# A change to a kernel

A Trainium2 kernel in raw Bass. Each change is traced through the code before it is run; then its result is given, and at the end why.

## The inputs

From the reference program:

~~~python
kernel_name = 'mk_prb_d1_jaxref_r8_3e673c'
~~~

The reference program's inputs, by name, type and shape:

~~~text
L0_attn_x: float32 [8, 512, 128]
L0_attn_ln_g: float32 [128]
L0_attn_ln_b: float32 [128]
L0_attn_combine_w: float32 [128, 256]
L0_attn_combine_b: float32 [128]
L0_attn_f_in_w: float32 [512, 128]
L0_attn_f_conv_w: float32 [256, 4]
L0_attn_f_conv_b: float32 [256]
L0_attn_f_x_w: float32 [40, 256]
L0_attn_f_dt_w: float32 [256, 8]
L0_attn_f_dt_b: float32 [256]
L0_attn_f_A_log: float32 [256, 16]
L0_attn_f_D: float32 [256]
L0_attn_f_out_w: float32 [128, 256]
L0_attn_b_in_w: float32 [512, 128]
L0_attn_b_conv_w: float32 [256, 4]
L0_attn_b_conv_b: float32 [256]
L0_attn_b_x_w: float32 [40, 256]
L0_attn_b_dt_w: float32 [256, 8]
L0_attn_b_dt_b: float32 [256]
L0_attn_b_A_log: float32 [256, 16]
L0_attn_b_D: float32 [256]
L0_attn_b_out_w: float32 [128, 256]
L0_ffn_router_w: float32 [8, 128]
L0_ffn_gate_w: float32 [8, 352, 128]
L0_ffn_up_w: float32 [8, 352, 128]
L0_ffn_down_w: float32 [8, 128, 352]
~~~

## The kernel

This version passes the check below. Parts that the changes do not touch are left out, as marked.

~~~python
import concourse.bass as bass
from concourse import mybir
from contextlib import ExitStack
F32 = mybir.dt.float32
I32 = mybir.dt.int32
U32 = mybir.dt.uint32
ALU = mybir.AluOpType
ACT = mybir.ActivationFunctionType
AX_X = mybir.AxisListType.X
P = 128
NB, L, H = 8, 512, 128
KB = L // P
NBLK = NB * KB
DI, DS, DR, NTAP = 256, 16, 8, 4
NDBC = DR + 2 * DS
G, DD = 4, 32
R = DS // G
J = DI // DD
RH = 2
NSTEP = J * R // RH
UNITS = 2 * NB
E, IF, IFP = 8, 352, 384
NCH = IFP // P
NTILE = NBLK + E - 1
EPS = 1e-5
LAST = UNITS * NSTEP
NP = 3
NA, NH = 4, 8
LEAD = 3
SUM_LAG = 2
LATE = 2
NW = 3
C_ON_DVE = (LAST - 5, LAST - 3, LAST - 1)
C_ID, C_TRI, C_SEL, C_IOTA, C_THR, C_NOTFIRST, C_TILE = 0, 128, 256, 288, 296, 328, 584
C_END = C_TILE + NTILE
NCOL = 14
def front_step(v, k):
    s0 = NSTEP * (v - 1)
    return s0 + k if s0 or k > 8 else max(0, (k + 8) // 2)
def fronts(m, k):
    return [v for v in range(1, UNITS) if front_step(v, k) == m]
def ln_step(c, part):
    return (0, 1, 3, 5)[part] if c == 1 else 1 + 6 * (c - 2) + (0, 4, 9, 12)[part]
def norms(m, part):
    return [c for c in range(1, NB) if ln_step(c, part) == m]
R0 = ln_step(NB - 1, 3) + 2
F0 = R0 + 24
G0 = F0 + 3 * NTILE + 11
def tiles_at(m, k):
    n, off = divmod(m - F0 - k, 3)
    return [n] if off == 0 and 0 <= n < NTILE else []
def gather_step(b):
    return G0 + 4 * b if b >= NB - LATE else max(G0 + 4 * b, NSTEP * (2 * b + 2) + 10)
def gathers(m, k):
    return [b for b in range(NB) if gather_step(b) + k == m]
def late_step(b):
    return NSTEP * (2 * b + 2) + (7 if b < NB - 1 else 1)
# ... lines 58 to 64 stand in the diff
    return s // 4, (s // 2) % 2, s % 2
def c_on_pool(m):
    return m + 1 - sum(x <= m for x in C_ON_DVE)
def c_on_dve(m):
    return sum(x <= m for x in C_ON_DVE)
def mamba_moe_kernel(nc, x, in_wT, conv_wT, x_wT, dt_wT, A_log, out_w, comb_wT, comb_b,
                     col_vectors, router_wT, gate_up, down, consts, out):
    ctx = ExitStack()
    with ctx:
        def sb(name, shape, dt=F32):
            return ctx.enter_context(nc.sbuf_tensor(name, shape, dt))
        def sem(name):
            return ctx.enter_context(nc.semaphore(name))
# ... lines 78 to 81 left out
        xn_d = dram("xn_scratch", (NBLK * P, H))
        xn2_d = dram("xn2_scratch", (NBLK * P, H))
        base_d = dram("base_scratch", (NBLK * P, H))
        attn_d = dram("attn_scratch", (NBLK * P, H))
        sorted_d = dram("sorted_tokens", (NTILE * P, H))
        ffn_d = dram("sorted_ffn", (NTILE * P, H))
        delta_d = dram("delta_scratch", (2, DD, J, L))
        du_d = dram("du_scratch", (2, DD, J, L))
        dbc_d = dram("dbc_scratch", (2, NDBC, L))
        def by_batch(t, b):
            return t.rearrange("(b k p) h -> b p k h", b=NB, p=P)[b]
        cst = sb("cst", [P, C_END])
        ones = sb("ones", [P, P])
        neg_half = sb("neg_half", [P, KB])
        w_in = sb("w_in", [P, 2, NTAP + 1, DI])
        w_x = sb("w_x", [P, 2, 2, NDBC])
        w_dt = sb("w_dt", [DR, 2, DI])
        diag_D = sb("diag_D", [P, 2, 2, P])
        w_out = sb("w_out", [P, 2, 2, H])
        cols = sb("cols", [P, 16])
        A_sb = sb("A_sb", [P, 2, J, R])
        rw = sb("rw", [P, E])
        comb_bias = sb("comb_bias", [1, H])
        xn = sb("xn", [P, KB, H])
        xn2 = sb("xn2", [P, KB, H])
        stats = sb("stats", [P, KB, 6])
        moments = sb("moments", [P, KB, 2])
        moments2 = sb("moments2", [P, KB, 2])
        rstd = sb("rstd", [P, KB])
        rstd2 = sb("rstd2", [P, KB])
        xnT = sb("xnT", [P, L])
        xn2_in = sb("xn2_in", [P, KB, H])
        xpad = sb("xpad", [P, 2, L + 6])
        xi = sb("xi", [P, 2, 2, L])
        tmpA = sb("tmpA", [P, 2, L])
        tmpB = sb("tmpB", [P, 2, L])
        du = tmpB
        zs = sb("zs", [P, 2, 2, L])
        dbc = sb("dbc", [NDBC, L])
        delta_rep = sb("delta_rep", [P, NP, 2, L])
        du_rep = sb("du_rep", [P, NP, 2, L])
        B_rep = sb("B_rep", [P, 2, R, L])
        C_rep = sb("C_rep", [P, 2, R, L])
        dA = sb("dA", [P, NA, RH * L + 1])
        hs = sb("hs", [P, NH, RH * L])
        yg = sb("yg", [P, 2, 2, L])
        base_in = sb("base_in", [P, KB, H])
        gu_w = sb("gu_w", [P, NW, 2, IFP])
        dn_w = sb("dn_w", [P, NW, NCH, H])
        xs = sb("xs", [P, 2, H])
        xsT = sb("xsT", [P, 2, P])
        th_f = sb("th_f", [P, 2, IFP])
        act_f = sb("act_f", [P, 2, IFP])
        ys = sb("ys", [P, 2, H])
        fin = (sb("fin", [P, KB, H]), xn)
        attn_in = sb("attn_in", [P, 2, KB, H])
        xin = attn_in
        logits = sb("logits", [P, NBLK, E])
        pos_u = sb("pos_u", [P, NBLK], U32)
        ej_i = sb("ej_i", [P, NTILE], I32)
        small = sb("small", [P, 64])
        def bank(name):
# ... lines 144 to 151 stand in the diff
        cwb = delta_rep[:, :, :, :].rearrange("p a b c -> p (a b c)")[:, 0:2 * NTAP * DI].rearrange(
            "p (d k c) -> p d k c", d=2, k=NTAP)
        inw_t = du_rep[:, :, :, :].rearrange("p a b c -> p (a b c)")[:, 0:2 * 2 * DI].rearrange(
            "p (d c) -> p d c", d=2)
        outw_t = hs[:, 0, 0:2 * DI].rearrange("p (d c) -> p d c", d=2)
        combw_t = hs[:, 1, 0:2 * H].rearrange("p (d o) -> p d o", d=2)
# ... lines 158 to 161 left out
        def scratch(i, n=NBLK * E):
            return gu_w[:, i // 3, :, :].rearrange("p a b -> p (a b)")[:, (i % 3) * 256:(i % 3) * 256 + n]
# ... lines 164 to 171 left out
        in_pair = sems("in_pair", NP)
# ... lines 173 to 176 left out
        in_expert = sems("in_expert", NW)
# ... lines 178 to 182 left out
        pe_first, pe_D, pe_y, pe_out = sem("pe_first"), sem("pe_D"), sem("pe_y"), sem("pe_out")
        pe_route, pe_xs, pe_gate, pe_up, pe_down = sem("pe_route"), sem("pe_xs"), sem("pe_gate"), sem("pe_up"), sem("pe_down")
        act_xnT, act_logits, act_xpad = sem("act_xnT"), sem("act_logits"), sem("act_xpad")
        act_th, act_thz, act_dbc, act_dt = sem("act_th"), sem("act_thz"), sem("act_dbc"), sem("act_dt")
        act_exp, act_log, act_A, act_decay = sem("act_exp"), sem("act_log"), sem("act_A"), sem("act_decay")
        act_first, act_thf, act_xsT, act_ys = sem("act_first"), sem("act_thf"), sem("act_xsT"), sem("act_ys")
        dve_const, dve_win, dve_cbias, dve_diag, dve_wout = sem("dve_const"), sem("dve_win"), sem("dve_cbias"), sem("dve_diag"), sem("dve_wout")
        dve_norm, dve_xn, dve_xn2 = sem("dve_norm"), sem("dve_xn"), sem("dve_xn2")
        dve_xi, dve_zs, dve_delta, dve_du, dve_first = sem("dve_xi"), sem("dve_zs"), sem("dve_delta"), sem("dve_du"), sem("dve_first")
        dve_mult, dve_scan, dve_C, dve_gated = sem("dve_mult"), sem("dve_scan"), sem("dve_C"), sem("dve_gated")
        dve_sum, dve_route, dve_half, dve_acted = sem("dve_sum"), sem("dve_route"), sem("dve_half"), sem("dve_acted")
# ... lines 194 to 196 left out
        N_PREFIX = 6
# ... lines 198 to 212 left out
        def wait_pair(e, q):
            if q == 0:
                e.wait_ge(act_first, 2)
                e.wait_ge(dve_first, 2)
            else:
                e.wait_ge(in_pair[q % NP], 32 * ((q - 1) // NP + 1 if q % NP else q // NP))
        def sync_program(e):
            e.dma_start(xin[:, 0, :, :], by_batch(x, 0)).then_inc(in_x[0], 16)
            e.dma_start(cwb.rearrange("p d k c -> p (d k c)"),
                        conv_wT.unsqueeze(0).broadcast_to([P, 2 * NTAP * DI])).then_inc(in_front, 16)
# ... lines 223 to 225 left out
            def store_norm(c):
                e.wait_ge(dve_xn, c + 1)
                e.dma_start(by_batch(xn_d, c), xn[:, :, :]).then_inc(out_xn, 16)
# ... lines 229 to 233 left out
            def store_dbc(v):
                e.wait_ge(act_dbc, v + 1)
                if v >= 2:
                    e.wait_ge(in_bc[v % 2], 32 * (v // 2))
                e.dma_start(dbc_d[v % 2], dbc[:, :]).then_inc(out_dbc, 16)
            def load_bc(v):
# ... lines 240 to 246 stand in the diff
                                dbc_d[k, row:row + DS, :].rearrange("(g r) t -> g (r t)", g=G)
                                .unsqueeze(1).broadcast_to([G, DD, R * L])).then_inc(in_bc[k], 16)
            def store_delta(v):
# ... lines 250 to 260 left out
            def load_pair(v, p):
                k, q = v % 2, 4 * v + p
                e.wait_ge(out_delta[p // 2], 32 * (v + 1))
                if q >= NP:
                    e.wait_ge(dve_scan, 4 * (q - NP) + 4)
                if q == 1:
                    e.wait_ge(dve_win, 4)
                for dst, src in ((delta_rep, delta_d), (du_rep, du_d)):
                    e.dma_start(dst[:, q % NP, :, :].rearrange("p j t -> p (j t)"),
                                src[k, :, 2 * p:2 * p + 2, :].rearrange("e j t -> e (j t)")
                                .unsqueeze(0).broadcast_to([G, DD, 2 * L])).then_inc(in_pair[q % NP], 16)
# ... lines 272 to 279 left out
            for n in range(0, NTILE, KB):
                w = min(KB, NTILE - n)
                e.dma_start(flat[:, n:n + w, :],
                            act_f[:, :, :].rearrange("p a c -> p (a c)")[:, 0:w * H].rearrange(
                                "p (n h) -> p n h", h=H)).then_inc(out_clear, 16)
            for m in range(STEPS):
                u, s = divmod(m, NSTEP)
# ... lines 287 to 294 left out
                for v in fronts(m, 12):
                    load_pair(v, 1)
                if s == 0 and u < UNITS:
# ... lines 298 to 306 stand in the diff
                for v in fronts(m, 10):
                    load_pair(v, 0)
                if s == 5 and u % 2 == 0 and u + 2 < UNITS:
# ... lines 310 to 314 left out
                if s == NSTEP - 2 and u % 2 == 1:
# ... lines 316 to 319 left out
                    e.dma_start(base_in[:, :, :], by_batch(base_d, b)).then_inc(in_base, 16)
                for b in range(NB):
                    if out_step(b, 5) == m:
                        e.wait_ge(dve_sum, b + 1)
                        dst = out if b >= NB - LATE else attn_d
                        e.dma_start(by_batch(dst, b), base_in[:, :, :]).then_inc(out_attn, 16)
                for c in range(NB):
# ... lines 327 to 332 left out
                for n in tiles_at(m, 0):
                    w = n % NW
# ... lines 335 to 338 left out
                    if n >= 2:
                        e.wait_ge(pe_xs, n - 1)
                    e.dma_start(xs[:, n % 2, :], sorted_d[n * P:(n + 1) * P, :]).then_inc(in_xs[n % 2], 16)
                    if n >= NW:
                        e.wait_ge(pe_down, n - NW + 1)
                    for dst, src in ((gu_w[:, w, :, :].rearrange("p a c -> p (a c)"), gate_up),
# ... lines 345 to 351 stand in the diff
                    if b < NB - LATE:
                        e.wait_ge(dve_fin, b + 1)
                        e.dma_start(by_batch(out, b), fin[b % 2][:, :, :]).then_inc(out_fin[b % 2], 16)
                for b in gathers(m, 0):
                    if b < NB - LATE:
# ... lines 357 to 362 left out
            e.wait_ge(out_attn, 16 * NB)
            for k in range(2):
                e.wait_ge(out_fin[k], 16 * (NB - LATE) // 2)
        def tensor_program(e):
            def turn_xn(c):
                e.wait_ge(dve_xn, c + 1)
# ... lines 369 to 392 stand in the diff
                    i = e.transpose(FB[0][:, k * P:(k + 1) * P], src[:, k, :], ident)
                i.then_inc(pe_x_turned, 1)
            def in_proj(v, h, part):
                b, d = divmod(v, 2)
                if part == 0:
# ... lines 398 to 403 stand in the diff
                    at = k if d == 0 else 2 * (NTAP - 1) - k
                    i = e.matmul(FB[1 - h][:, :], w_in[:, d, k, h * P:(h + 1) * P], xpad[:, b % 2, at:at + L],
                                 start=(k == 0), stop=(k == NTAP - 1))
                if part:
                    i.then_inc(pe_in, 1)
            def z_proj(v, h):
                b, d = divmod(v, 2)
                e.wait_ge(act_th, 2 * v + h + 1)
                e.matmul(FB[1 - h][:, :], w_in[:, d, NTAP, h * P:(h + 1) * P], xpad[:, b % 2, 3:3 + L],
                         start=True, stop=True).then_inc(pe_z, 1)
            def x_proj(v):
                d = v % 2
# ... lines 416 to 451 stand in the diff
                i = 2 * u + h
                if i == 0:
                    e.wait_ge(dve_diag, 4)
                if i >= 2:
                    e.wait_ge(dve_gated, i - 1)
                e.matmul(Y[h][:, :], diag_D[:, u % 2, h, :], xi[:, u % 2, h, :],
                         start=True, stop=False, skip_group_check=True).then_inc(pe_D, 1)
            def sum_states(u, s):
                p, rh, jj = place(s)
                m, h = NSTEP * u + s, p // 2
                wait_c(e, m)
                for r in range(RH):
                    for w in range(2):
                        c = (2 * p + w) % 4
                        i = e.matmul(Y[h][c * DD:(c + 1) * DD, :], sel, hs[:, (m - 1 + w) % NH, r * L:(r + 1) * L],
                                     start=False, stop=(rh == 1 and r == RH - 1), skip_group_check=True)
# ... lines 468 to 492 stand in the diff
            in_proj(0, 0, 0)
            in_proj(0, 0, 1)
            in_proj(0, 1, 0)
# ... lines 496 to 501 left out
            for m in range(STEPS):
                u, s = divmod(m, NSTEP)
                for c in norms(m, 2):
# ... lines 505 to 514 stand in the diff
                for v in fronts(m, -5):
                    in_proj(v, 1, 0)
                    z_proj(v, 0)
                for v in fronts(m, -3):
# ... lines 519 to 524 stand in the diff
                for b in range(NB):
                    if out_step(b, 4) == m:
                        bias_mm(b)
                    for q in range(4):
                        if out_step(b, q) == m:
# ... lines 530 to 571 stand in the diff
                        skip_mm(u2, s2 // 8)
                    sum_states(u2, s2)
        def scalar_program(e):
            e.dma_start(w_x[:, :, :, :], x_wT).then_inc(in_rest, 16)
            e.dma_start(w_dt[:, :, :], dt_wT).then_inc(in_rest, 16)
            e.dma_start(A_sb[:, :, :, :], A_log).then_inc(in_rest, 16)
            e.dma_start(outw_t, out_w).then_inc(in_rest, 16)
            e.dma_start(combw_t, comb_wT).then_inc(in_rest, 16)
            e.dma_start(rw[:, :], router_wT).then_inc(in_rest, 16)
# ... lines 581 to 591 stand in the diff
                    e.wait_ge(dve_const, 4)
                    e.wait_ge(in_front, 64)
                if b >= 2:
                    e.wait_ge(pe_z, 2 * (2 * b - 3) + 2)
                e.activation(xpad[:, b % 2, 3:3 + L], FB[0][:, :], ACT.Identity,
                             scale=cols[:, 12:13], bias=cols[:, 13:14]).then_inc(act_xpad, 1)
            def xi_act(v, h):
# ... lines 599 to 603 left out
                e.activation(tmpA[:, h, :], FB[1 - h][:, :], ACT.Identity, bias=conv_bias(v % 2, h))
                e.activation(tmpB[:, h, :], FB[1 - h][:, :], ACT.Tanh, bias=conv_bias(v % 2, h)).then_inc(act_th, 1)
            def z_act(v, h):
                e.wait_ge(pe_z, 2 * v + h + 1)
                e.wait_ge(dve_xi, 2 * v + h + 1)
                e.activation(tmpB[:, h, :], FB[1 - h][:, :], ACT.Tanh).then_inc(act_thz, 1)
            def dbc_out(v):
                e.wait_ge(pe_dbc, v + 1)
# ... lines 612 to 618 stand in the diff
                    e.wait_ge(dve_zs, 2 * v + h + 1)
                    e.activation(tmpA[:, h, :], FB[1 - h][:, :], ACT.Relu, bias=dt_bias(v % 2, h))
                    e.activation(tmpB[:, h, :], FB[1 - h][:, :], ACT.Abs, bias=dt_bias(v % 2, h)).then_inc(act_dt, 1)
                e.wait_ge(act_dt, 2 * v + 2)
# ... lines 623 to 626 left out
            def decay(m):
                u, s = divmod(m, NSTEP)
                p, rh, jj = place(s)
# ... lines 630 to 635 left out
                if m >= NA:
                    e.wait_ge(dve_scan, m - NA + 1)
                src = delta_rep[:, q % NP, jj, 1:L] if d == 0 else delta_rep[:, q % NP, jj, 0:L - 1]
                for r in range(RH):
                    i = e.activation(dA[:, m % NA, r * L + 1:(r + 1) * L], src, ACT.Exp,
                                     scale=A_sb[:, d, 2 * p + jj, RH * rh + r:RH * rh + r + 1])
# ... lines 642 to 655 left out
            for j in range(2):
                e.wait_ge(pe_first, j + 1)
                e.copy(delta_rep[:, 0, j, :], (GB, UB)[j][:, :]).then_inc(act_first, 1)
            for m in range(LEAD):
                decay(m)
            for m in range(STEPS):
                if m + LEAD < LAST:
                    decay(m + LEAD)
                for c in norms(m, 2):
# ... lines 665 to 671 stand in the diff
                    xi_act(v, 0)
                for v in fronts(m, -3):
                    xi_act(v, 1)
                for v in fronts(m, 0):
# ... lines 676 to 694 stand in the diff
                        e.wait_ge(dve_acted, n - 1)
                    e.activation(th_f[:, n % 2, :], GB[:, 0:IFP], ACT.Tanh, scale=0.5).then_inc(act_thf, 1)
        def vector_program(e):
            def moments_of(src, mom, r, i):
                for k in range(KB):
# ... lines 700 to 702 left out
                for k in range(KB):
# ... lines 704 to 706 left out
                e.tensor_scalar(r[:, :], mom[:, :, 1], EPS, None, ALU.add).then_inc(dve_norm, 1)
            def normalize(dst, src, mom, r, done):
                for k in range(KB):
                    o = e.tensor_scalar(dst[:, k, :], src[:, k, :], mom[:, k, 0:1], r[:, k:k + 1],
                                        ALU.subtract, ALU.mult)
                o.then_inc(done, 1)
# ... lines 713 to 717 left out
            def ln_second(c):
# ... lines 719 to 724 left out
                normalize(xn, xin[:, c % 2, :, :], moments, rstd, dve_xn)
                e.wait_ge(dve_xn, c + 1)
                moments_of(xn, moments2, rstd2, 2 * c + 1)
            def ln_third(c):
# ... lines 729 to 732 left out
                normalize(xn2, xn, moments2, rstd2, dve_xn2)
            def xi_mul(v, h):
# ... lines 735 to 738 left out
                e.scalar_tensor_tensor(xi[:, v % 2, h, :], tmpB[:, h, :], 1.0, tmpA[:, h, :],
                                       ALU.add, ALU.mult).then_inc(dve_xi, 1)
            def z_mul(v, h):
                e.wait_ge(act_thz, 2 * v + h + 1)
                if v >= 2:
                    e.wait_ge(dve_gated, 2 * (v - 2) + h + 1)
                e.scalar_tensor_tensor(zs[:, v % 2, h, :], tmpB[:, h, :], 1.0, FB[1 - h][:, :],
                                       ALU.add, ALU.mult).then_inc(dve_zs, 1)
            def du_B(m):
                u, s = divmod(m, NSTEP)
                p, rh, jj = place(s)
                q = 4 * u + p
                if s % 4 == 0:
# ... lines 752 to 773 stand in the diff
                e.wait_ge(dve_scan, m + 1)
                e.tensor_tensor(hs[:, m % NH, :], hs[:, m % NH, :],
                                C_rep[:, u % 2, RH * rh:RH * rh + RH, :].rearrange("p r t -> p (r t)"),
                                ALU.mult).then_inc(dve_C, 1)
            def gate(u, h):
                e.wait_ge(pe_y, (NSTEP * u + 8 * h + 7) // 2 + 1)
                if u >= 2:
                    e.wait_ge(pe_out, 4 * (u // 2))
                e.tensor_tensor(yg[:, u % 2, h, :], Y[h][:, :], zs[:, u % 2, h, :], ALU.mult).then_inc(dve_gated, 1)
            def out_add(b):
                e.wait_ge(pe_out, 4 * b + 4)
                if b >= NB - LATE:
# ... lines 786 to 792 stand in the diff
                ke, ek = "p (k e) -> p k e", "p (e k) -> p e k"
                iota = cst[:, C_IOTA:C_IOTA + E].unsqueeze(1).broadcast_to([P, NBLK, E])
                best, low = small[:, 0:32], small[:, 32:64]
                e.wait_ge(act_logits, NB)
                e.tensor_reduce(best, logits[:, :, :], AX_X, ALU.max).then_inc(dve_route, 1)
                e.wait_ge(dve_route, 1)
                e.tensor_tensor(val.rearrange(ke, e=E), logits[:, :, :],
                                best.unsqueeze(2).broadcast_to([P, NBLK, E]), ALU.is_ge).then_inc(dve_route, 1)
                e.wait_ge(dve_route, 2)
                e.scalar_tensor_tensor(val.rearrange(ke, e=E), val.rearrange(ke, e=E), -float(E), iota,
                                       ALU.mult, ALU.add).then_inc(dve_route, 1)
                e.wait_ge(dve_route, 3)
                e.tensor_reduce(low, val.rearrange(ke, e=E), AX_X, ALU.min).then_inc(dve_route, 1)
                e.wait_ge(dve_route, 4)
# ... lines 807 to 814 stand in the diff
                e.wait_ge(dve_route, 8)
                e.tensor_tensor(pref, pref, cum, ALU.add).then_inc(dve_route, 1)
                e.wait_ge(dve_route, 9)
                e.tensor_tensor(pref, pref, cnt, ALU.subtract).then_inc(dve_route, 1)
                e.wait_ge(dve_route, 10)
                total = cum.rearrange(ek, e=E)[:, :, NBLK - 1:NBLK].broadcast_to([P, E, NBLK])
                thr = cst[:, C_THR:C_THR + NBLK].unsqueeze(1).broadcast_to([P, E, NBLK])
                e.tensor_tensor(tmp.rearrange(ek, e=E), total, thr, ALU.is_gt).then_inc(dve_route, 1)
                e.wait_ge(dve_route, 11)
                ntile, end, first = small[:, 0:E], small[:, E:2 * E], small[:, 2 * E:3 * E]
                e.tensor_reduce(ntile, tmp.rearrange(ek, e=E), AX_X, ALU.add).then_inc(dve_route, 1)
                e.wait_ge(dve_route, 12)
                e.tensor_tensor_scan(end, ones[:, 0:E], ntile, 0.0, ALU.mult, ALU.add).then_inc(dve_route, 1)
# ... lines 828 to 830 left out
                e.scalar_tensor_tensor(
                    pref.rearrange(ek, e=E), first.unsqueeze(2).broadcast_to([P, E, NBLK]), float(P),
                    pref.rearrange(ek, e=E), ALU.mult, ALU.add).then_inc(dve_route, 1)
                e.wait_ge(dve_route, 15)
                e.tensor_tensor(pref, pref, one, ALU.mult).then_inc(dve_route, 1)
                e.wait_ge(dve_route, 16)
                e.tensor_reduce(low, pref.rearrange("p (e k) -> p k e", e=E), AX_X, ALU.add).then_inc(dve_route, 1)
                e.wait_ge(dve_route, 17)
                e.tensor_copy(pos_u[:, :], low).then_inc(dve_route, 2)
                te = scratch(6, NTILE * E)
                e.tensor_tensor(
                    te.rearrange("p (n e) -> p n e", e=E), end.unsqueeze(1).broadcast_to([P, NTILE, E]),
                    cst[:, C_TILE:C_TILE + NTILE].unsqueeze(2).broadcast_to([P, NTILE, E]),
                    ALU.is_le).then_inc(dve_route, 1)
                e.wait_ge(dve_route, 20)
                e.tensor_reduce(tmp[:, 0:NTILE], te.rearrange("p (n e) -> p n e", e=E), AX_X,
                                ALU.add).then_inc(dve_route, 1)
                e.wait_ge(dve_route, 21)
                e.tensor_scalar(ej_i[:, :], tmp[:, 0:NTILE], float(E - 1), None, ALU.min).then_inc(dve_route, 1)
            e.memset(ones[:, :], 1.0).then_inc(dve_const, 1)
            e.memset(neg_half[:, :], -0.5).then_inc(dve_const, 1)
            e.memset(xpad[:, :, 0:NTAP - 1], 0.0).then_inc(dve_const, 1)
            e.memset(xpad[:, :, L + NTAP - 1:], 0.0).then_inc(dve_const, 1)
            e.memset(dA[:, :, 0:RH * L + 1:L], 0.0).then_inc(dve_const, 1)
# ... lines 855 to 857 left out
            for d in range(2):
                e.scalar_tensor_tensor(
                    w_in[:, d, 0:NTAP, :], inw_t[:, d, 0:DI].unsqueeze(1).broadcast_to([P, NTAP, DI]), 0.5,
                    cwb[:, d, :, :], ALU.mult, ALU.mult).then_inc(dve_win, 1)
                e.tensor_scalar(w_in[:, d, NTAP, :], inw_t[:, d, DI:2 * DI], 0.5, None, ALU.mult).then_inc(dve_win, 1)
            e.tensor_scalar(cols[:, 0:4], cols[:, 0:4], 0.5, None, ALU.mult).then_inc(dve_cbias, 1)
            ln_third(0)
            for d in range(2):
                for h in range(2):
# ... lines 867 to 873 stand in the diff
            z_mul(0, 1)
            for h in range(2):
                e.wait_ge(act_log, h + 1)
                e.tensor_tensor(tmpA[:, h, :], tmpA[:, h, :], tmpB[:, h, :], ALU.add).then_inc(dve_delta, 1)
                e.wait_ge(dve_delta, h + 1)
# ... lines 879 to 886 stand in the diff
                    ln_first(c)
                for c in norms(m, 2):
# ... lines 889 to 891 left out
                if s == 12 and u < UNITS:
                    gate(u, 0)
                if s == 4 and 1 <= u <= UNITS:
                    gate(u - 1, 1)
                for v in fronts(m, -2):
# ... lines 897 to 903 stand in the diff
                for b in range(NB - LATE, NB):
                    if late_step(b) == m:
                        e.wait_ge(in_gather[b % 2], 64 * (b // 2 + 1))
                        e.wait_ge(in_base, 16 * (b + 1))
                        e.tensor_tensor(base_in[:, :, :], base_in[:, :, :], fin[b % 2][:, :, :],
                                        ALU.add).then_inc(dve_late, 1)
                for b in range(NB):
                    if out_step(b, 5) == m:
# ... lines 912 to 918 stand in the diff
                    if n == 0:
                        e.wait_ge(out_clear, 160)
                    e.scalar_tensor_tensor(th_f[:, n % 2, :], th_f[:, n % 2, :], 1.0, GB[:, 0:IFP],
                                           ALU.add, ALU.mult).then_inc(dve_half, 1)
                    e.wait_ge(dve_half, n + 1)
                    e.wait_ge(pe_up, n + 1)
                    e.scalar_tensor_tensor(act_f[:, n % 2, :], th_f[:, n % 2, :], 0.5, UB[:, 0:IFP],
                                           ALU.mult, ALU.mult).then_inc(dve_acted, 1)
                for b in gathers(m, 8):
                    if b < NB - LATE:
                        e.wait_ge(in_attn[b % 2], 16 * (b // 2 + 1))
# ... lines 930 to 938 stand in the diff
        def gpsimd_program(e):
            def inverse_root(r, i):
# ... lines 941 to 944 left out
            def add_base(c):
                e.wait_ge(dve_xn, c + 1)
                e.tensor_tensor(xin[:, c % 2, :, :], xin[:, c % 2, :, :], xn[:, :, :], ALU.add).then_inc(pool_base, 1)
            e.memset(act_f[:, :, :], 0.0).then_inc(pool_zero, 1)
# ... lines 949 to 951 left out
            for m in range(STEPS):
                u, s = divmod(m, NSTEP)
# ... lines 954 to 958 left out
                for v in fronts(m, 8):
                    for h in range(2):
                        e.wait_ge(act_log, 2 * v + h + 1)
                        e.tensor_tensor(tmpA[:, h, :], tmpA[:, h, :], tmpB[:, h, :], ALU.add).then_inc(pool_delta, 1)
                        e.wait_ge(pool_delta, 2 * (v - 1) + h + 1)
                        e.wait_ge(dve_xi, 2 * v + h + 1)
                        e.tensor_tensor(du[:, h, :], tmpA[:, h, :], xi[:, v % 2, h, :], ALU.mult).then_inc(pool_du, 1)
                for c in range(NB):
                    for k in range(KB):
                        if R0 + 3 + 2 * c + k // 2 == m:
# ... lines 969 to 973 left out
                            e.indirect_dma_start(
                                out=sorted_d, out_offset=bass.IndirectOffsetOnAxis(
                                    ap=pos_u[:, c * KB + k:c * KB + k + 1], axis=0),
                                in_=attn_in[:, c % 2, k, :], in_offset=None).then_inc(out_sort[c % 2], 16)
                for b in gathers(m, 0):
                    if b == 0:
                        e.wait_ge(out_ys[0], 16 * (NTILE + 1) // 2)
                        e.wait_ge(out_ys[1], 16 * (NTILE // 2))
                    if b == 1:
                        e.wait_ge(out_xn, 16 * NB)
                        e.wait_ge(dve_xn2, NB)
                        e.wait_ge(pe_xn_turned, NB)
                    if b in (2, 3, 4, 5, 6, 7):
                        e.wait_ge(out_fin[b % 2], 16 * (b // 2))
                    for k in range(KB):
                        e.indirect_dma_start(
                            out=fin[b % 2][:, k, :], out_offset=None, in_=ffn_d,
                            in_offset=bass.IndirectOffsetOnAxis(
                                ap=pos_u[:, b * KB + k:b * KB + k + 1], axis=0)).then_inc(in_gather[b % 2], 16)
                if m < LAST and m not in C_ON_DVE:
                    p, rh, jj = place(s)
                    e.wait_ge(dve_scan, m + 1)
                    if s == 0:
                        e.wait_ge(in_bc[u % 2], 32 * (u // 2 + 1))
                    e.tensor_tensor(hs[:, m % NH, :], hs[:, m % NH, :],
                                    C_rep[:, u % 2, RH * rh:RH * rh + RH, :].rearrange("p r t -> p (r t)"),
                                    ALU.mult).then_inc(pool_C, 1)
        block = ctx.enter_context(nc.Block())
# ... lines 1002 to 1006 left out
def shape_constants():
# ... lines 1008 to 1011 left out
    c[:, C_SEL:C_SEL + DD] = np.tile(np.eye(DD), (G, 1))
    c[:, C_IOTA:C_IOTA + E] = np.arange(E)
    c[:, C_THR:C_THR + NBLK] = P * np.arange(NBLK)
    c[:, C_NOTFIRST:C_NOTFIRST + E * NBLK] = np.tile(np.arange(NBLK) > 0, E)
# ... lines 1016 to 1060 left out
~~~

## The check

Each version is built for the chip and then run in the instruction-level simulator with its race detector on. The run must end, and the outputs must be finite and agree with the reference within bounds. A version can fail by a data race, a semaphore race, a deadlock, NaN or inf, wrong values, a read of memory that it has not written, or a refusal by the build. The simulator fills memory that was never written with NaN and refuses most reads of bytes that still belong to an earlier tile. The race detector takes semaphore waits and drains, with what follows from them, as order. Queue order serves between TensorE's matmuls and transposes, except in the row-tile case below; on another engine it does not order a compute instruction's write after an earlier compute instruction's read, whatever the distance. It also counts as data races, when nothing orders them, two engines on one PSUM bank and 32-partition quadrant, reads included; two matmuls from different row tiles of one tiling mode into one bank and quadrant; and two Pool instructions in which different Q7 cores both read or both write the same 16 partitions, the cores being counted from each operand's start partition. A wait on an engine's compute instruction covers its earlier compute instructions. Most reads of SBUF or PSUM bytes last written under another tensor's name are refused, padding included.

## Change 1, to the kernel above

~~~diff
--- before.py
+++ after.py
@@ -58,7 +58,7 @@
 def out_step(b, k):
     s0 = NSTEP * (2 * b + 1)
     if b < NB - 1:
-        return s0 + NSTEP + (5, 6, 7, 8, 5, 12)[k]
+        return s0 + NSTEP + (6, 6, 6, 6, 6, 7)[k]
     return s0 + (13, 13, 14, NSTEP + 4, 13, NSTEP + 4)[k]
 STEPS = max(LAST + SUM_LAG, late_step(NB - 1) + 1, out_step(NB - 1, 5) + 1, gather_step(NB - 1) + 9)
 def place(s):
@@ -144,8 +144,8 @@
             return ctx.enter_context(nc.psum_tensor(name, [P, 512], F32))
         Y = [bank("y0"), bank("y1")]
         FB = [bank("front0"), bank("front1")]
-        MB = bank("mixed")
-        GB, UB, TB = bank("gate"), bank("up"), bank("turn")
+        GB, UB = bank("gate"), bank("up")
+        in_b = ctx.enter_context(nc.psum_tensor("in_b", [P, RH * L], F32))
         ident = cst[:, C_ID:C_ID + P]
         tri = cst[:, C_TRI:C_TRI + P]
         sel = cst[:, C_SEL:C_SEL + DD]
@@ -240,7 +240,7 @@
                 k = v % 2
                 e.wait_ge(out_dbc, 16 * (v + 1))
                 if v >= 2:
-                    e.wait_ge(dve_mult, NSTEP // 2 * (v - 1))
+                    e.wait_ge(dve_mult, NSTEP * (v - 1))
                     wait_c(e, NSTEP * (v - 1) - 1)
                 for dst, row in ((B_rep, DR), (C_rep, DR + DS)):
                     e.dma_start(dst[:, k, :, :].rearrange("p r t -> p (r t)"),
@@ -298,9 +298,9 @@
                     load_pair(u, 2)
                 if s == 4 and u < UNITS:
                     load_pair(u, 3)
-                for v in fronts(m, 2):
+                for v in fronts(m, 3):
                     store_dbc(v)
-                for v in fronts(m, 3):
+                for v in fronts(m, 4):
                     load_bc(v)
                 for v in fronts(m, 8):
                     store_delta(v)
@@ -345,7 +345,7 @@
                                      (dn_w[:, w, :, :].rearrange("p a c -> p (a c)"), down)):
                         ex = e.value_load(ej_i[0:1, n:n + 1], min_val=0, max_val=E - 1)
                         e.dma_start(dst, src[bass.ds(ex, 1)].rearrange("a p c -> p (a c)")).then_inc(in_expert[w], 16)
-                for n in tiles_at(m, 9):
+                for n in tiles_at(m, 7):
                     e.wait_ge(act_ys, n + 1)
                     e.dma_start(ffn_d[n * P:(n + 1) * P, :], ys[:, n % 2, :]).then_inc(out_ys[n % 2], 16)
                 for b in gathers(m, 8):
@@ -369,24 +369,27 @@
                 if c == 0:
                     e.wait_ge(in_front, 64)
                 elif c == 1:
-                    e.wait_ge(dve_first, 2)
+                    e.wait_ge(act_first, 1)
                 else:
                     e.wait_ge(act_logits, c)
                 for k in range(KB):
-                    i = e.transpose(TB[:, k * P:(k + 1) * P], xn[:, k, :], ident)
+                    i = e.transpose(GB[:, k * P:(k + 1) * P], xn[:, k, :], ident)
                 i.then_inc(pe_xn_turned, 1)
             def router(c):
                 e.wait_ge(act_xnT, c + 1)
                 if c == 0:
                     e.wait_ge(in_rest, 112)
                 for k in range(KB):
-                    i = e.matmul(TB[:, k * E:(k + 1) * E], xnT[:, k * P:(k + 1) * P], rw[:, :], start=True, stop=True)
+                    i = e.matmul(GB[:, k * E:(k + 1) * E], xnT[:, k * P:(k + 1) * P], rw[:, :], start=True, stop=True)
                 i.then_inc(pe_logits, 1)
             def turn_x(b):
                 src = xn2_in if b else xn2
                 if b:
                     e.wait_ge(in_xn2, 16 * b)
-                    e.wait_ge(act_dt, 4 * b)
+                    if b == 1:
+                        e.wait_ge(act_dt, 4)
+                    else:
+                        e.wait_ge(dve_sum, b - 1)
                 else:
                     e.wait_ge(dve_xn2, 1)
                 for k in range(KB):
@@ -398,6 +401,8 @@
                     e.wait_ge(act_xpad, b + 1)
                     if v == 0:
                         e.wait_ge(dve_win, 4)
+                    elif v == 1:
+                        e.wait_ge(dve_first, 2)
                     elif h == 0 or d == 1:
                         e.wait_ge(act_dt, 2 * (v - 1) + h + 1)
                 for k in range(2 * part, 2 * part + 2):
@@ -416,36 +421,31 @@
                 e.wait_ge(dve_xi, 2 * v + 2)
                 if v == 0:
                     e.wait_ge(in_rest, 112)
-                    e.wait_ge(dve_wout, 1)
-                elif v >= 4 and d == 0:
-                    e.wait_ge(dve_sum, (v - 4) // 2 + 1)
-                elif v == 1:
-                    e.wait_ge(dve_first, 2)
-                else:
-                    e.wait_ge(act_dbc, v)
+                e.wait_ge(dve_zs, 2 * v + 1)
                 for h in range(2):
-                    i = e.matmul(MB[0:NDBC, :], w_x[:, d, h, :], xi[:, v % 2, h, :], start=(h == 0), stop=(h == 1))
+                    i = e.matmul(FB[1][0:NDBC, :], w_x[:, d, h, :], xi[:, v % 2, h, :], start=(h == 0), stop=(h == 1))
                 i.then_inc(pe_dbc, 1)
             def dt_proj(v):
                 d = v % 2
                 e.wait_ge(act_dbc, v + 1)
                 for h in range(2):
-                    e.wait_ge(dve_zs, 2 * v + h + 1)
+                    if h:
+                        e.wait_ge(dve_zs, 2 * v + 2)
                     e.matmul(FB[1 - h][:, :], w_dt[:, d, h * P:(h + 1) * P], dbc[0:DR, :],
                              start=True, stop=True).then_inc(pe_dt, 1)
             def first_pair():
                 wait_delta(e, 0, 0)
                 e.wait_ge(act_logits, 1)
+                e.wait_ge(dve_wout, 1)
                 for j in range(2):
                     for g in range(G):
                         i = e.matmul((GB, UB)[j][g * DD:(g + 1) * DD, :], ident[:, j * DD:(j + 1) * DD],
                                      tmpA[:, 0, :], start=True, stop=True, skip_group_check=True)
                     i.then_inc(pe_first, 1)
                 wait_du(e, 0, 0)
-                e.wait_ge(act_dbc, 1)
                 for j in range(2):
                     for g in range(G):
-                        i = e.matmul((TB, MB)[j][g * DD:(g + 1) * DD, :], ident[:, j * DD:(j + 1) * DD],
+                        i = e.matmul(FB[j][g * DD:(g + 1) * DD, :], ident[:, j * DD:(j + 1) * DD],
                                      du[:, 0, :], start=True, stop=True, skip_group_check=True)
                     i.then_inc(pe_first, 1)
             def skip_mm(u, h):
@@ -468,25 +468,25 @@
                 i.then_inc(pe_y, 1)
             def bias_mm(b):
                 if b < NB - 1:
-                    e.wait_ge(act_dbc, min(2 * b + 4, UNITS))
+                    e.wait_ge(act_dt, 2 * (2 * b + 3) + 2)
                 else:
                     e.wait_ge(dve_sum, NB - 1)
                 if b == 0:
                     e.wait_ge(dve_const, 1)
-                e.matmul(MB[:, :].rearrange("p (k h) -> p k h", k=KB), ones[0:1, :],
+                e.matmul(FB[0][:, :].rearrange("p (k h) -> p k h", k=KB), ones[0:1, :],
                          comb_bias[:, :].unsqueeze(1).broadcast_to([1, KB, H]),
                          start=True, stop=False, skip_group_check=True)
             def out_mm(b, q):
                 e.wait_ge(dve_gated, 4 * b + q + 1)
                 for k in range(KB):
-                    i = e.matmul(MB[:, k * H:(k + 1) * H], yg[:, q // 2, q % 2, k * P:(k + 1) * P],
+                    i = e.matmul(FB[0][:, k * H:(k + 1) * H], yg[:, q // 2, q % 2, k * P:(k + 1) * P],
                                  w_out[:, q // 2, q % 2, :], start=False, stop=(q == 3), skip_group_check=True)
                 i.then_inc(pe_out, 1)
             turn_xn(0)
             router(0)
             for d in range(2):
                 for h in range(2):
-                    i = e.matmul(MB[:, (2 * d + h) * H:(2 * d + h + 1) * H], outw_t[:, d, h * P:(h + 1) * P],
+                    i = e.matmul(UB[:, (2 * d + h) * H:(2 * d + h + 1) * H], outw_t[:, d, h * P:(h + 1) * P],
                                  combw_t[:, d, :], start=True, stop=True)
             i.then_inc(pe_wout, 1)
             turn_x(0)
@@ -505,10 +505,10 @@
                     turn_xn(c)
                 for c in norms(m, 3):
                     router(c)
-                for v in fronts(m, -9):
+                for v in fronts(m, -8):
                     if v % 2 == 0:
                         turn_x(v // 2)
-                for v in fronts(m, -8):
+                for v in fronts(m, -7):
                     in_proj(v, 0, 0)
                 for v in fronts(m, -6):
                     in_proj(v, 0, 1)
@@ -519,6 +519,7 @@
                     in_proj(v, 1, 1)
                 for v in fronts(m, 1):
                     z_proj(v, 1)
+                for v in fronts(m, 2):
                     x_proj(v)
                 for v in fronts(m, 4):
                     dt_proj(v)
@@ -530,42 +531,38 @@
                             out_mm(b, q)
                 if m == R0:
                     e.wait_ge(dve_route, N_PREFIX - 1)
-                    e.wait_ge(act_logits, NB)
-                    e.matmul(TB[:, 0:256], tri, scratch(0), start=True, stop=True)
-                    e.matmul(TB[:, 256:512], ones[:, :], scratch(0), start=True, stop=True).then_inc(pe_route, 1)
-                for n in tiles_at(m, 8):
-                    w = n % NW
+                    e.wait_ge(act_first, 2)
+                    e.matmul(UB[:, 0:256], tri, scratch(0), start=True, stop=True)
+                    e.matmul(UB[:, 256:512], ones[:, :], scratch(0), start=True, stop=True).then_inc(pe_route, 1)
+                for n in tiles_at(m, 7):
                     e.wait_ge(dve_acted, n + 1)
-                    if n + 1 < NTILE:
-                        e.wait_ge(act_xsT, n + 2)
-                    else:
-                        e.wait_ge(act_ys, n)
                     for c in range(NCH):
-                        i = e.matmul(TB[:, 0:H], act_f[:, n % 2, c * P:(c + 1) * P], dn_w[:, w, c, :],
+                        i = e.matmul(UB[:, IFP:IFP + H], act_f[:, n % 2, c * P:(c + 1) * P], dn_w[:, n % NW, c, :],
                                      start=(c == 0), stop=(c == NCH - 1))
                     i.then_inc(pe_down, 1)
                 for n in tiles_at(m, 4):
                     e.wait_ge(in_xs[n % 2], 16 * (n // 2 + 1))
                     if n == 0:
-                        e.wait_ge(dve_route, N_PREFIX + 1)
-                    elif n == 1:
-                        e.wait_ge(act_xsT, 1)
+                        e.wait_ge(act_logits, NB)
                     else:
-                        e.wait_ge(act_ys, n - 1)
-                    e.transpose(TB[:, 0:P], xs[:, n % 2, :], ident).then_inc(pe_xs, 1)
+                        e.wait_ge(dve_half, n)
+                    e.transpose(GB[:, IFP:IFP + P], xs[:, n % 2, :], ident).then_inc(pe_xs, 1)
                 for n in tiles_at(m, 5):
                     w = n % NW
                     e.wait_ge(act_xsT, n + 1)
                     e.wait_ge(in_expert[w], 32 * (n // NW + 1))
+                    for c in range(NCH):
+                        i = e.matmul(GB[:, c * P:(c + 1) * P], gu_w[:, w, 0, c * P:(c + 1) * P], xsT[:, n % 2, :],
+                                     start=True, stop=True)
+                    i.then_inc(pe_gate, 1)
                     if n == 0:
-                        e.wait_ge(act_first, 2)
+                        e.wait_ge(dve_route, N_PREFIX + 1)
                     else:
-                        e.wait_ge(dve_acted, n)
-                    for a, dst, done in ((0, GB, pe_gate), (1, UB, pe_up)):
-                        for c in range(NCH):
-                            i = e.matmul(dst[:, c * P:(c + 1) * P], gu_w[:, w, a, c * P:(c + 1) * P], xsT[:, n % 2, :],
-                                         start=True, stop=True)
-                        i.then_inc(done, 1)
+                        e.wait_ge(act_ys, n)
+                    for c in range(NCH):
+                        i = e.matmul(UB[:, c * P:(c + 1) * P], gu_w[:, w, 1, c * P:(c + 1) * P], xsT[:, n % 2, :],
+                                     start=True, stop=True)
+                    i.then_inc(pe_up, 1)
                 if m >= SUM_LAG and (m - SUM_LAG) % 2 and m - SUM_LAG < LAST:
                     u2, s2 = divmod(m - SUM_LAG, NSTEP)
                     if s2 % 8 == 1:
@@ -581,11 +578,11 @@
             e.dma_start(comb_bias[:, :], comb_b).then_inc(in_rest, 16)
             def turned_xn(c):
                 e.wait_ge(pe_xn_turned, c + 1)
-                e.copy(xnT[:, :], TB[:, :]).then_inc(act_xnT, 1)
+                e.copy(xnT[:, :], GB[:, :]).then_inc(act_xnT, 1)
             def keep_logits(c):
                 e.wait_ge(pe_logits, c + 1)
                 e.copy(logits[:, c * KB:(c + 1) * KB, :].rearrange("p k e -> p (k e)"),
-                       TB[:, 0:KB * E]).then_inc(act_logits, 1)
+                       GB[:, 0:KB * E]).then_inc(act_logits, 1)
             def turned_x(b):
                 e.wait_ge(pe_x_turned, b + 1)
                 if b == 0:
@@ -612,7 +609,7 @@
                 if v >= 1:
                     e.wait_ge(out_dbc, 16 * v)
                     e.wait_ge(pe_dt, 2 * v)
-                e.copy(dbc[:, :], MB[0:NDBC, :]).then_inc(act_dbc, 1)
+                e.copy(dbc[:, :], FB[1][0:NDBC, :]).then_inc(act_dbc, 1)
             def softplus(v):
                 for h in range(2):
                     e.wait_ge(pe_dt, 2 * v + h + 1)
@@ -665,7 +662,7 @@
                     turned_xn(c)
                 for c in norms(m, 3):
                     keep_logits(c)
-                for v in fronts(m, -9):
+                for v in fronts(m, -8):
                     if v % 2 == 0:
                         turned_x(v // 2)
                 for v in fronts(m, -5):
@@ -676,19 +673,20 @@
                     z_act(v, 0)
                 for v in fronts(m, 2):
                     z_act(v, 1)
+                for v in fronts(m, 3):
                     dbc_out(v)
                 for v in fronts(m, 5):
                     softplus(v)
-                for n in tiles_at(m, 9):
+                for n in tiles_at(m, 7):
                     e.wait_ge(pe_down, n + 1)
                     if n >= 2:
                         e.wait_ge(out_ys[n % 2], 16 * (n // 2))
-                    e.copy(ys[:, n % 2, :], TB[:, 0:H]).then_inc(act_ys, 1)
+                    e.copy(ys[:, n % 2, :], UB[:, IFP:IFP + H]).then_inc(act_ys, 1)
                 for n in tiles_at(m, 4):
                     e.wait_ge(pe_xs, n + 1)
                     if n >= 2:
                         e.wait_ge(pe_up, n - 1)
-                    e.copy(xsT[:, n % 2, :], TB[:, 0:P]).then_inc(act_xsT, 1)
+                    e.copy(xsT[:, n % 2, :], GB[:, IFP:IFP + P]).then_inc(act_xsT, 1)
                 for n in tiles_at(m, 5):
                     e.wait_ge(pe_gate, n + 1)
                     if n >= 2:
@@ -752,22 +750,26 @@
                     wait_pair(e, q)
                 if s == 0:
                     e.wait_ge(in_bc[u % 2], 32 * (u // 2 + 1))
+                if m:
+                    e.wait_ge(dve_scan, m)
+                e.tensor_tensor(
+                    in_b[:, :].rearrange("p (r t) -> p r t", r=RH),
+                    du_rep[:, q % NP, jj, :].unsqueeze(1).broadcast_to([P, RH, L]),
+                    B_rep[:, u % 2, RH * rh:RH * rh + RH, :], ALU.mult).then_inc(dve_mult, 1)
+            def scan(m):
+                d, n = (m // NSTEP) % 2, RH * L
                 if m >= NH:
-                    e.wait_ge(pe_y, (m + 1 - NH) // 2 + 1)
+                    e.wait_ge(pe_y, (m - NH) // 2 + 1)
                 if m == 0:
                     e.wait_ge(dve_wout, 1)
-                e.tensor_tensor(
-                    hs[:, m % NH:m % NH + 2, :].rearrange("p j (r t) -> p j r t", r=RH),
-                    du_rep[:, q % NP, :, :].unsqueeze(2).broadcast_to([P, 2, RH, L]),
-                    B_rep[:, u % 2, RH * rh:RH * rh + RH, :].unsqueeze(1).broadcast_to([P, 2, RH, L]),
-                    ALU.mult).then_inc(dve_mult, 1)
-            def scan(m):
-                d, n = (m // NSTEP) % 2, RH * L
-                e.wait_ge(dve_mult, m // 2 + 1)
                 e.wait_ge(act_decay, m + 1)
-                a = dA[:, m % NA, 0:n] if d == 0 else dA[:, m % NA, 1:n + 1][:, ::-1]
-                b = hs[:, m % NH, :] if d == 0 else hs[:, m % NH, :][:, ::-1]
-                e.tensor_tensor_scan(b, a, b, 0.0, ALU.mult, ALU.add).then_inc(dve_scan, 1)
+                e.wait_ge(dve_mult, m + 1)
+                if d == 0:
+                    e.tensor_tensor_scan(hs[:, m % NH, :], dA[:, m % NA, 0:n], in_b[:, :], 0.0,
+                                         ALU.mult, ALU.add).then_inc(dve_scan, 1)
+                else:
+                    e.tensor_tensor_scan(hs[:, m % NH, :][:, ::-1], dA[:, m % NA, 1:n + 1][:, ::-1],
+                                         in_b[:, :][:, ::-1], 0.0, ALU.mult, ALU.add).then_inc(dve_scan, 1)
             def times_C(m):
                 u, s = divmod(m, NSTEP)
                 p, rh, jj = place(s)
@@ -786,7 +788,7 @@
                     e.wait_ge(dve_late, b - (NB - LATE) + 1)
                 else:
                     e.wait_ge(in_base, 16 * (b + 1))
-                e.tensor_tensor(base_in[:, :, :].rearrange("p k h -> p (k h)"), MB[:, :],
+                e.tensor_tensor(base_in[:, :, :].rearrange("p k h -> p (k h)"), FB[0][:, :],
                                 base_in[:, :, :].rearrange("p k h -> p (k h)"), ALU.add).then_inc(dve_sum, 1)
             def route():
                 one, val, pref, cnt, cum, tmp = (scratch(i) for i in range(6))
@@ -807,8 +809,8 @@
                 e.tensor_tensor(one.rearrange("p (e k) -> p k e", e=E), val.rearrange(ke, e=E),
                                 low.unsqueeze(2).broadcast_to([P, NBLK, E]), ALU.is_equal).then_inc(dve_route, 1)
                 e.wait_ge(pe_route, 1)
-                e.tensor_copy(cnt, TB[:, 256:512]).then_inc(dve_route, 1)
-                e.tensor_copy(pref, TB[:, 0:256]).then_inc(dve_route, 1)
+                e.tensor_copy(cnt, UB[:, 256:512]).then_inc(dve_route, 1)
+                e.tensor_copy(pref, UB[:, 0:256]).then_inc(dve_route, 1)
                 e.wait_ge(dve_route, 7)
                 e.tensor_tensor_scan(cum, cst[:, C_NOTFIRST:C_NOTFIRST + 256], cnt, 0.0,
                                      ALU.mult, ALU.add).then_inc(dve_route, 1)
@@ -867,7 +869,7 @@
                     e.tensor_scalar(diag_D[:, d, h, :], ident, cols[:, 8 + 2 * d + h:9 + 2 * d + h], None,
                                     ALU.mult).then_inc(dve_diag, 1)
             e.wait_ge(pe_wout, 1)
-            e.tensor_copy(w_out[:, :, :, :].rearrange("p d h o -> p (d h o)"), MB[:, :]).then_inc(dve_wout, 1)
+            e.tensor_copy(w_out[:, :, :, :].rearrange("p d h o -> p (d h o)"), UB[:, :]).then_inc(dve_wout, 1)
             xi_mul(0, 0)
             xi_mul(0, 1)
             z_mul(0, 0)
@@ -879,8 +881,8 @@
                 e.tensor_tensor(du[:, h, :], tmpA[:, h, :], xi[:, 0, h, :], ALU.mult).then_inc(dve_du, 1)
             for j in range(2):
                 e.wait_ge(pe_first, 3 + j)
-                e.tensor_copy(du_rep[:, 0, j, :], (TB, MB)[j][:, :]).then_inc(dve_first, 1)
-            du_B(0)
+                e.tensor_copy(du_rep[:, 0, j, :], FB[j][:, :]).then_inc(dve_first, 1)
+            e.wait_ge(dve_first, 2)
             for m in range(STEPS):
                 u, s = divmod(m, NSTEP)
                 for c in norms(m, 1):
@@ -897,7 +899,6 @@
                     xi_mul(v, 0)
                 for v in fronts(m, 1):
                     xi_mul(v, 1)
-                for v in fronts(m, 3):
                     z_mul(v, 0)
                 for v in fronts(m, 4):
                     z_mul(v, 1)
@@ -912,7 +913,7 @@
                         out_add(b)
                 if m == R0:
                     route()
-                for n in tiles_at(m, 8):
+                for n in tiles_at(m, 6):
                     e.wait_ge(act_thf, n + 1)
                     if n >= 2:
                         e.wait_ge(pe_down, n - 1)
@@ -930,9 +931,8 @@
                         e.wait_ge(in_gather[b % 2], 64 * (b // 2 + 1))
                         e.tensor_tensor(fin[b % 2][:, :, :], fin[b % 2][:, :, :], attn_in[:, b % 2, :, :],
                                         ALU.add).then_inc(dve_fin, 1)
-                if m + 1 < LAST and m % 2:
-                    du_B(m + 1)
                 if m < LAST:
+                    du_B(m)
                     scan(m)
                     if m in C_ON_DVE:
                         times_C(m)
~~~

### Trace

1. The hunks in order.
- `out_step`: for b<7 bias and four products at +6, add at +7.
- PSUM: `MB` and `TB` go; `in_b` [P,1024] F32 arrives.
- `load_bc`: `dve_mult` threshold becomes NSTEP*(v-1); `store_dbc`/`load_bc` move to offsets 3/4; ffn store to 7.
- TensorE: `turn_xn`, `router` to GB; `turn_x` waits change; `in_proj` gets a v==1 wait; `x_proj` to FB[1][0:40]; `first_pair` du half to FB; bias/out to FB[0]; w_out product and route to UB; down to UB[384:512], xs transpose to GB[384:512]; turn_x/in_proj offsets shift.
- ScalarE: matching sources, `dbc_out` at 3, ys at 7.
- VectorE: `du_B` once per step into `in_b`, `scan` from `in_b` to `hs`; matching PSUM sources; z_mul(v,0) at 1; expert work at 6.

2. PSUM space: y0, y1, front0, front1, gate, up are 6 banks of 2 KiB; `in_b` is 4 KiB, 2 banks. The total is 16 KiB per partition, exactly full. Only VectorE touches `in_b`. Its scan takes dA from SBUF and one tensor from PSUM, so the Trainium skill's limit of one PSUM tensor input holds. The multiply reads two SBUF tensors and writes fp32 to PSUM, which is legal. The one-bank limit is stated for matmuls; reads over several banks by one instruction are stated as allowed, while a VectorE write over two banks is not described beyond the 16 KiB address row.

3. Is `in_b` overwritten while scan m-1 reads it? `if m: e.wait_ge(dve_scan, m)` means scan m-1 has completed. The scan's own read follows `e.wait_ge(dve_mult, m + 1)`. At m=0 no earlier reader exists. The per-step index is jj=s%2, so m=0,1 use du columns 0,1 and hs slots 0,1 as the old paired form did. At m=255: s=15, p=3, rh=1, jj=1, slot 7. Values agree.

4. hs reuse: scan 8 waits pe_y>=1, the product that read slots 0 and 1; scan 9 waits (9-8)//2+1=1, the same one; scan 255 waits 247//2+1=124, covering states 246 and 247. The Pool product on the slot is ahead of that TensorE read through `wait_c`. `outw_t`/`combw_t` in slots 0,1 are guarded by dve_wout>=1 at m=0, and VectorE itself waited pe_wout.

5. `load_bc(v)`: the last multiply of unit v-2 is m=16(v-1)-1, count 16(v-1). The new threshold is exact. `load_pair` waits dve_scan, 4(q-3)+4, which implies the multiplies of pair q-3. The read of du_rep slot 0 follows `e.wait_ge(dve_first, 2)`.

6. FB[1] for one v: in_proj h=0, two ScalarE reads (act_th), z_proj, tanh read (act_thz), z_mul(v,0) read (dve_zs 2v+1), x_proj. Could x_proj collide with z_mul? `e.wait_ge(dve_zs, 2 * v + 1)` closes that. dbc_out waits pe_dbc, dt_proj h=0 waits act_dbc, softplus reads, and in_proj(v+1,0,0) waits act_dt 2v+1. For v=1 it waits dve_first 2, after both FB copies.

7. FB[0]: in_proj h=1, xi reads, z_proj(v,1), z reads, dt_proj h=1 after dve_zs 2v+2, softplus. Then the output for b: bias_mm at step 16(2b+2)+6 waits act_dt 2(2b+3)+2, the softplus of v=2b+3 at offset 5. For b=0 this is 8. For b=6 it is 32, the final count. All four out_mm follow bias in the same step, so no other start=True intervenes. The add is at +7; turn_x(b+2) at +8 waits dve_sum b+1. turn_x(1), at step 8, waits act_dt 4, with no output yet. in_proj(v even, h=1) waits act_xpad, after turn_x was read.

8. The last output, b=7: bias at 253, products at 253, 253, 254, 260. Does another group clear FB[0]'s bits meanwhile? The last front is v=15, softplus at 229, and bias waits dve_sum 7, reached at 231. Nothing writes FB[0] afterwards. At 260 gate(15,1) stands before out_add in the VectorE code.

9. First pair: GB and UB written after act_logits 1 and dve_wout 1. The du half writes FB after wait_delta/wait_du. Is FB[0] still read by softplus h=1? The softplus waits act_dt 2v+2 before the exp and log work, and delta waits act_log, so both FB reads precede the delta. The helper bodies are left out. turn_xn(1) waits act_first 1, the GB copy, and later ones wait act_logits c.

10. GB in the expert phase, tile n: transpose waits dve_half n; xsT copy waits pe_xs n+1; gate waits act_xsT n+1; tanh waits pe_gate; VectorE waits act_thf n+1 and raises dve_half to n+1. The next transpose waits that. For tile 0 the guard is act_logits 8, for tile 38 dve_half 38. No two engines overlap on the bank. Columns 0:384 and 384:512 are disjoint, and no accumulation is open there.

11. UB: route writes after act_first 2; dve_route is 5 at the wait, then the two copies make 6 and 7. Up of tile 0 waits N_PREFIX+1=7. Then VectorE reads up (pe_up), down waits dve_acted n+1, ys copy waits pe_down, up n+1 waits act_ys n+1. The three down matmuls are consecutive, first with start=True, so cleared bits harm nothing; up data is already consumed.

12. Is there a cycle in expert steps? At F0+3n: xs +4, gate/up +5, VectorE +6, down and ys +7. Up n needs ys n-1, issued by ScalarE at +4. Transpose n+1 at +7 needs the half at +6. Tanh needs gate, which precedes the blocked up. The load of tile n needs down n-3, at 3n-2. No cycle.

13. Front cycle at v=1 with halved offsets: TensorE in_proj(1,0,0) at 0; part 1, in_proj(1,1,0) and z_proj(1,0) at 1; in_proj(1,1,1) at 2; z_proj(1,1) at 4; x_proj at 5; dt_proj at 6. VectorE at 4 does xi_mul(1,1), then z_mul(1,0), needing ScalarE's z_act at 4, whose own needs are dve_xi 3 from step 3 and scan 3. x_proj at 5 finds dve_zs 3. dbc_out at 5 and softplus at 6 follow; z_mul(1,1) at 6 has act_thz 4 from step 5. No cycle. For later v, z_mul(v,0) at +1 needs gate(v-2,0), eleven or more steps back. z_mul(v,1) at +4 stands after the gate of that step.

14. Startup: x_proj(0) now needs z_mul(0,0), hence z_proj(0,0) and z_act(0,0). The TensorE and ScalarE prologue orders are left out; VectorE's printed order has z_mul(0,0) after both xi_mul and no wait on dbc. Nothing printed contradicts the loop's order, z before dbc.

15. Late adds: b=6 late add and out_add both fall at 231, late first in code; its gather was issued at 221 (G0=197). base_in was loaded from step 222. The store waits dve_sum at 231. This closes.

16. Weighing: no printed fault. The riskiest accesses are x_proj into FB[1], closed by the dve_zs 2v+1 wait, and the `in_b` rewrite, closed by the dve_scan wait. The remaining risks are the unseen prologue order and the two-bank VectorE write. The forecast is a pass.

Verdict before the run: it passes the check (chance of passing: 86 in 100).

### Result

The version passed the check. It also gave the right result on a Trainium2 chip.

## Why change 1 passed

A near version failed with a data race:

~~~text
RaceCondition: Single-core race (core 0)
WRITE(in_b) without proper synchronization with prior op READ(in_b) which is DVE instruction #64, but this WRITE is only synchronized with DVE instructions through #63.
Prior Instruction I-5943 : DVE TensorScalarPtr wait:S[dve_mult]>=2 out=[dt.float32@hs_set+1024:[[8192, 128], [1, 1024]]] in=[dt.float32@dA_set+1025:[[4100, 128], [1, 1024]], 0, dt.float32@in_b_set:[[1024, 128], [1, 1024]]] op0=AluOpType.mult reverse0=False op1=AluOpType.add reverse1=False apply_transpose=False is_tensor_scalar_addr=False is_scalar_tensor_tensor=True is_tensor_tensor_scan=True negate_second_output=False  update:S[dve_scan]++1
[cut]
~~~

From that version to this one:

~~~diff
--- before.py
+++ after.py
@@ -751,4 +751,6 @@
                 if s == 0:
                     e.wait_ge(in_bc[u % 2], 32 * (u // 2 + 1))
+                if m:
+                    e.wait_ge(dve_scan, m)
                 e.tensor_tensor(
                     in_b[:, :].rearrange("p (r t) -> p r t", r=RH),
@@ -899,5 +901,5 @@
                     xi_mul(v, 1)
                     z_mul(v, 0)
-                for v in fronts(m, 3):
+                for v in fronts(m, 4):
                     z_mul(v, 1)
                 for b in range(NB - LATE, NB):
~~~

The riskiest new object is `in_b`: one PSUM buffer, written by `du_B(m)` and read by `scan(m)` in every step, where the old form spread the products over eight `hs` slots. `e.wait_ge(dve_mult, m + 1)` orders each read after its write. `if m: e.wait_ge(dve_scan, m)` orders the next write after the read, since `dve_scan` reaches m when scan m-1 completes.

The near version lacked exactly that second wait. Its message names a DVE scan that waits `S[dve_mult]>=2`, writes `hs_set+1024` (slot 1), reads `dA_set+1025` and `in_b_set`: this is `scan(1)`. The later WRITE(in_b) is likely `du_B(2)`, ordered only through DVE instruction #63, while the scan is #64. Why an earlier pair was not reported is not printed.

The deciding rule is in the check's text and the message shows it: queue order on VectorE does not order a write after an earlier read, so a semaphore wait or an explicit drain is needed. The moved `z_mul(v, 1)` touches neither `in_b` nor its waits.

The other shared banks hold too: `x_proj` enters FB[1] after `dve_zs` 2v+1, and the output group enters FB[0] after `act_dt` 2(2b+3)+2 for b<7 and after `dve_sum` 7 for b=7.

The trace in hindsight. The forecast was right. Step 3 decided it, with the `dve_scan` wait, and step 6 closed FB[1].
Step 13 is false in "eleven or more steps back": `gate(v-2,0)` runs at 16(v-2)+12 and `z_mul(v,0)` at 16(v-1)+1, five steps apart. The order still holds.
Step 2 is false in "a VectorE write over two banks is not described": the Trainium skill's SBUF page records VectorE PSUM writes with a later step of one 2 KiB row landing in the next bank of the same partition, which is the shape of `in_b`.
Steps 9 and 14 rested on left-out helpers and prologue lines; the simulator pass settles the startup order for the check, and the correct chip run settles that the two-bank write works there.

To carry over. When a rotating VectorE buffer becomes a single one that is rewritten each step, look for a semaphore wait from the last reader to the next write, even when both run on VectorE.
